# Gated delta-rule layer, then an attention layer with mixture of experts

A Trainium2 kernel in Tile, and a series of changes to it. Each change is traced through the code, then its result is given.

The first layer walks sixteen key heads; each has two sequences of 512 tokens in four chunks and two value units per sequence. TensorE forms the convolution inputs, Gram matrices, merged block inverses and chunk products in PSUM, ScalarE applies the table functions, VectorE and GpSimd do most of the elementwise work, and small per-head matrices pass through DRAM to change layout. The loop prepares the keys of head h + 2 (`keys_pre`, `keys`, `base`) and inverts for head h + 1 while `scan` runs the recurrence of head h; the output projection of head h - 1 is added into `acc` afterwards. Every tag has a fixed number of slots, a slot passes on when the last access to its tile is done, and the framework derives all semaphores from the accesses. The helper `table` chains the table activations so that they issue in program order on ScalarE.

## The inputs

The reference program's inputs, by name, type and shape:

~~~text
L0_attn_x: float32 [2, 512, 256]
L0_attn_rope_cache: float32 [512, 128]
L0_attn_position_ids: int32 [1, 512]
L0_attn_W_qkvz: float32 [256, 12288]
L0_attn_W_ba: float32 [256, 64]
L0_attn_conv_w: float32 [8192, 4]
L0_attn_dt_bias: float32 [32]
L0_attn_A_log: float32 [32]
L0_attn_norm_w: float32 [128]
L0_attn_W_out: float32 [4096, 256]
L0_ffn_w_gate_up: float32 [2048, 256]
L0_ffn_w_proj: float32 [256, 1024]
L1_attn_w_q: float32 [256, 256]
L1_attn_w_k: float32 [256, 64]
L1_attn_w_v: float32 [256, 64]
L1_attn_w_o: float32 [256, 256]
L1_attn_attn_norm_w: float32 [256]
L1_attn_moe_norm_w: float32 [256]
L1_attn_gate_w: float32 [256, 8]
L1_attn_w1: float32 [8, 256, 128]
L1_attn_w3: float32 [8, 256, 128]
L1_attn_w2: float32 [8, 128, 256]
L1_ffn_w1: float32 [1024, 256]
L1_ffn_b1: float32 [1024]
L1_ffn_w2: float32 [256, 1024]
L1_ffn_b2: float32 [256]
~~~

## The kernel

This version passes the check below. Parts that the changes do not touch are left out, as marked.

~~~python
import math
from contextlib import ExitStack, nullcontext
import numpy as np
import concourse.bass as bass
import concourse.tile as tile
from concourse import mybir
from concourse._compat import with_exitstack
F32 = mybir.dt.float32
F32R = mybir.dt.float32r
BF16 = mybir.dt.bfloat16
AF = mybir.ActivationFunctionType
ALU = mybir.AluOpType
AX = mybir.AxisListType
PSUM = bass.MemoryType.PSUM
DRAM = bass.MemoryType.DRAM
P = 128
D = 256
KD = D // P
B = 2
T = 512
N = B * T
HK = 16
HV = 32
NC = T // P
FF0 = 1024
FF1 = 1024
NH = 16
HD = 16
NE = 8
# ... lines 30 to 32 left out
def mm_group(nc, out, pairs):
    last = len(pairs) - 1
    for n, (lhsT, rhs) in enumerate(pairs):
        nc.tensor.matmul(out, lhsT, rhs, start=n == 0, stop=n == last)
def split(nc, hi, lo, src, hi_engine=None, lo_engine=None):
    if hi_engine is None or hi_engine is nc.scalar:
        nc.scalar.copy(hi, src)
    else:
        hi_engine.tensor_copy(hi, src)
    (lo_engine or nc.gpsimd).tensor_tensor(lo, src, hi.bitcast(F32), ALU.subtract)
def mm_split(nc, out, pairs, start=True, stop=True):
    steps = []
    for (ah, al), (bh, bl) in pairs:
        if bl is not None:
            steps.append((ah, bl))
        steps.append((ah, bh))
        if al is not None:
            steps.append((al, bh))
    last = len(steps) - 1
    for n, (lhsT, rhs) in enumerate(steps):
        nc.tensor.matmul(out, lhsT, rhs, start=start and n == 0, stop=stop and n == last)
def rsqrt(g, y, x):
    g.nc.gpsimd.tensor_tensor(y, x, g.half.to_broadcast(list(x.shape)), ALU.pow)
def token_layernorm(g, dst, src):
    nc = g.nc
    nt = src.shape[1]
    st = g.tmp.tile([P, nt, 6], F32, tag="bnst", name="bnst")
    mv = g.tmp.tile([P, nt, 2], F32, tag="bnmv", name="bnmv")
# ... lines 61 to 63 left out
    r = g.tmp.tile([P, nt], F32, tag="bnr", name="bnr")
# ... lines 65 to 69 left out
def channels(g, src, outs, tag="tr", seqs=range(B)):
    nc = g.nc
    for b in seqs:
        for k in range(KD):
            ps = g.psum(tag)
            for c in range(NC):
                nc.tensor.transpose(ps[:, c * P : (c + 1) * P], src[:, b * NC + c, k * P : (k + 1) * P], g.ident)
            outs(k, slice(b * T, (b + 1) * T), ps)
def ternary_groups(g, pool, wT, raw, width, kt):
    nc = g.nc
    for k in range(kt):
        for c0 in range(0, width, T):
            w = min(T, width - c0)
            c = slice(c0, c0 + w)
            def t(name):
                return pool.tile([P, T], BF16, tag=name, name=name)[:, :w]
# ... lines 86 to 98 left out
def ffn0(g, acc, xh, xl, w_gu, w_proj):
    nc, tc = g.nc, g.tc
    nf = FF0 // P
    with tc.tile_pool(name="f0w", bufs=1) as wp, tc.tile_pool(name="f0t", bufs=2) as tp:
        gu_raw = wp.tile([P, KD, 2 * FF0], F32, tag="gu_raw", name="gu_raw")
        pr_raw = wp.tile([P, nf, D], F32, tag="pr_raw", name="pr_raw")
        block = wp.tile([P, P], F32, tag="block", name="block")
        nc.sync.dma_start(out=block, in_=g.block)
        g.block64 = wp.tile([P, P], BF16, tag="blk", name="blk")
# ... lines 108 to 111 left out
        guT = wp.tile([P, KD, 2 * FF0], F32R, tag="guT", name="guT")
        prT = wp.tile([P, nf, D], F32R, tag="prT", name="prT")
        ternary_groups(g, tp, guT, gu_raw, 2 * FF0, KD)
        ternary_groups(g, tp, prT, pr_raw, D, nf)
        for b in range(B):
            t = slice(b * T, (b + 1) * T)
            hh = tp.tile([P, nf, T], F32R, tag="f0h", name="f0h", bufs=1)
            hl = tp.tile([P, nf, T], F32R, tag="f0l", name="f0l", bufs=1)
            tot = g.psum("lv")[0:1, :]
            for f in range(nf):
# ... lines 122 to 125 left out
                h = tp.tile([P, T], F32, tag="f0s", name="f0s")
                nc.scalar.activation(h, pg, AF.Silu)
                nc.vector.tensor_tensor(h, pu, h, ALU.mult)
                split(nc, hh[:, f, :], hl[:, f, :], h)
                sq = tp.tile([P, T], F32, tag="f0q", name="f0q")
                nc.scalar.activation(sq, h, AF.Square)
                nc.tensor.matmul(tot, g.ones[:, 0:1], sq, start=f == 0, stop=f == nf - 1)
            r = tp.tile([1, T], F32, tag="f0r", name="f0r")
# ... lines 134 to 137 left out
            rc = tp.tile([P, NC], F32, tag="f0c", name="f0c")
# ... lines 139 to 146 left out
def gates(g, pool, xh, xl, w_ba, dt_bias, a_log):
    nc, tc = g.nc, g.tc
    nt = B * NC
    def keep(name):
        return pool.tile([P, nt, HV], F32, tag=name, name=name)
    beta, ngc, neg, kd, el = keep("beta"), keep("ngc"), keep("neg"), keep("kd"), keep("el")
    rows = g.dram.tile([B, 2, HV, T], F32, tag="rows", name="rows")
    with tc.tile_pool(name="gt", bufs=1) as tp:
        def t(name):
            return tp.tile([P, nt, HV], F32, tag=name, name=name)
        wba = tp.tile([P, KD, 2 * HV], F32, tag="wba", name="wba")
        nc.sync.dma_start(out=wba, in_=w_ba.rearrange("(k p) n -> p k n", p=P))
        wh = tp.tile([P, KD, 2 * HV], F32R, tag="wbah", name="wbah")
        wl = tp.tile([P, KD, 2 * HV], F32R, tag="wbal", name="wbal")
        split(nc, wh, wl, wba, lo_engine=nc.vector)
        dtb = tp.tile([P, HV], F32, tag="dtb", name="dtb")
        nc.sync.dma_start(out=dtb, in_=dt_bias.partition_broadcast(P))
        na = tp.tile([P, HV], F32, tag="na", name="na")
# ... lines 165 to 173 left out
        upper = tp.tile([P, P], F32, tag="upper", name="upper")
        after = tp.tile([P, P], F32, tag="after", name="after")
        nc.sync.dma_start(out=upper, in_=g.upper)
        nc.sync.dma_start(out=after, in_=g.after)
        def heads(x):
            return x.rearrange("p t (g r) -> p t g r", r=2)
        nc.scalar.activation(heads(beta), bav[:, :, :, 0:2], AF.Exp, scale=-1.0)
        nc.vector.tensor_scalar(beta, beta, 1.0, None, op0=ALU.add)
        nc.vector.reciprocal(beta, beta)
        nc.vector.tensor_tensor(heads(lg), bav[:, :, :, 2:4], dtb.rearrange("p (g r) -> p g r", r=2).unsqueeze(1).to_broadcast([P, nt, HK, 2]), ALU.add)
        nc.vector.tensor_scalar(e, lg, -1.0, None, op0=ALU.mult)
        nc.vector.tensor_tensor(e, e, lg, ALU.min)
# ... lines 186 to 200 left out
        for b in range(B):
            for w, src in ((0, gc), (1, eg)):
                hc = tp.tile([P, HV, NC], F32, tag="hc", name="hc", bufs=2)
# ... lines 204 to 206 left out
                hr = tp.tile([P, P], F32, tag="hr", name="hr", bufs=2)
# ... lines 208 to 210 left out
def delta_rule(g, acc, xh, xl, w_qkvz, w_ba, conv_w, dt_bias, a_log, norm_w, w_out):
    nc, tc = g.nc, g.tc
    U = 2 * NC
    with ExitStack() as st:
        def pool(name, bufs):
            return st.enter_context(tc.tile_pool(name=name, bufs=bufs))
        wp, cp = pool("gw", 1), pool("gc", 1)
        beta, ngc, neg, kd, el, rows = gates(g, cp, xh, xl, w_ba, dt_bias, a_log)
        yp, up = pool("gy", 2), pool("gu", 1)
        conv = cp.tile([P, 64, 4], F32, tag="conv", name="conv")
        nc.sync.dma_start(out=conv, in_=conv_w)
        normw = cp.tile([P, 1], F32, tag="normw", name="normw")
# ... lines 223 to 225 left out
        for n in range(nxt):
            x = cp.tile([P, U, P], F32, tag=f"xt{n}", name=f"xt{n}")
            nc.gpsimd.memset(x, 0.0)
            xts.append(x)
        for n in range(2):
            x = cp.tile([P, U, 64], F32, tag=f"xb{n}", name=f"xb{n}")
            nc.gpsimd.memset(x, 0.0)
            xbs.append(x)
        last = []
        def table(out, in_, func, **kw):
            with ExitStack() as after:
                while last:
                    after.enter_context(tc.issue_after(last.pop()))
                last.append(nc.scalar.activation(out, in_, func, **kw).ins)
        ws = {}
        def load(name, c0, width, bufs):
            hi = wp.tile([P, KD, width], F32R, tag=f"{name}h", name=f"{name}h", bufs=bufs)
            lo = wp.tile([P, KD, width], F32R, tag=f"{name}l", name=f"{name}l", bufs=bufs)
            for c in range(0, width, 2 * P):
                raw = wp.tile([P, KD, 2 * P], F32, tag="raw", name="raw", bufs=2)
                nc.sync.dma_start(out=raw, in_=w_qkvz[:, c0 + c : c0 + c + 2 * P].rearrange("(k p) n -> p k n", p=P))
                split(nc, hi[:, :, c : c + 2 * P], lo[:, :, c : c + 2 * P], raw)
            ws[name] = hi, lo
        def convolved(name, group, b, dst):
            s = slice(b * T + group % 4 * P, b * T + (group % 4 + 1) * P)
            wh, wl = ws[name]
            ps = g.psum("mm")
            mm_split(nc, ps, [((xh[:, k, s], xl[:, k, s]), (wh[:, k, :], wl[:, k, :])) for k in range(KD)])
            tap = conv[:, group, :]
            nc.scalar.activation(dst, ps, AF.Identity, scale=tap[:, 3:4])
            for j in (1, 2, 3):
                nc.vector.scalar_tensor_tensor(dst[:, j:], ps[:, : T - j], tap[:, 3 - j : 4 - j], dst[:, j:], op0=ALU.mult, op1=ALU.add)
# ... lines 258 to 261 left out
        def chunk_rows(src):
            ps = g.psum("tr").rearrange("p (c d) -> p c d", c=NC)
            for c in range(NC):
                nc.tensor.transpose(ps[:, c, :], src[:, c * P : (c + 1) * P], g.ident)
            return ps
        def squares(dst, ps):
            for c in range(NC):
                nc.scalar.activation(ps[:, c, :], ps[:, c, :], AF.Square, accum_out=dst[:, c : c + 1])
        def keys_pre(h):
            seqs = []
            for b in range(B):
                s = Seq()
                s.b, s.h = b, h
                s.k = yp.tile([P, T], F32, tag="k", name="k", bufs=8)
                convolved("wk", HK + h, b, s.k)
                seqs.append(s)
            return seqs
        def weights(h):
            if h + 2 < HK and (h + 2) % 4 == 0:
                load("wk", (HK // 4 + (h + 2) // 4) * 6 * P, T, 1)
            if h % 4 == 0:
                load("wq", h // 4 * 6 * P, T, 1)
            if h % 2 == 0:
                load("wv", (HK // 2 + h // 2) * 6 * P, T, 1)
            load("wz", h * 6 * P + T, 2 * P, 1)
        def keys_norm(h, seqs):
            for s in seqs:
                ps = chunk_rows(s.k)
                s.rows = yp.tile([P, NC, P], F32, tag="krows", name="krows", bufs=6)
                nc.scalar.copy(s.rows, ps)
                s.ss = up.tile([P, NC], F32, tag="kss", name="kss", bufs=6)
                squares(s.ss, ps)
        def keys_decay(h, seqs):
            for s in seqs:
                b = s.b
                cols = slice(b * NC, (b + 1) * NC)
                rk = up.tile([P, NC], F32, tag="rk", name="rk", bufs=2)
                r2 = up.tile([P, NC], F32, tag="r2", name="r2", bufs=2)
                s.rinv = up.tile([P, NC], F32, tag="rinv", name="rinv", bufs=6)
                nc.vector.tensor_scalar(s.ss, s.ss, 1e-6, None, op0=ALU.add)
                rsqrt(g, rk, s.ss)
                nc.vector.tensor_tensor(s.rinv, s.ss, rk, ALU.mult)
                nc.vector.tensor_tensor(r2, rk, rk, ALU.mult)
                s.c = up.tile([P, NC, 2], F32, tag="cc", name="cc", bufs=6)
                s.nc = up.tile([P, NC, 2], F32, tag="ncc", name="ncc", bufs=6)
                s.ckd = up.tile([P, NC, 2], F32, tag="ckd", name="ckd", bufs=6)
                vh = slice(2 * h, 2 * h + 2)
                nc.vector.tensor_tensor(s.c, beta[:, cols, vh], r2.unsqueeze(2).to_broadcast([P, NC, 2]), ALU.mult)
                nc.vector.tensor_scalar(s.nc, s.c, -1.0, None, op0=ALU.mult)
                nc.vector.tensor_tensor(s.ckd, s.c, kd[:, cols, vh], ALU.mult)
                s.units = []
                for r in range(2):
                    u = Unit()
                    u.s, u.r, u.vh = s, r, 2 * h + r
                    u.e = up.tile([P, NC, P], F32, tag="e", name="e", bufs=12)
                    nc.sync.dma_start(out=u.e.rearrange("p c i -> p (c i)"), in_=rows[b, 0, u.vh, :].partition_broadcast(P))
                    nc.gpsimd.affine_select(out=u.e, in_=u.e, pattern=[[0, NC], [1, P]], compare_op=ALU.is_ge, fill=-1e30, base=0, channel_multiplier=-1)
                    for c in range(NC):
                        table(u.e[:, c, :], u.e[:, c, :], AF.Exp, bias=ngc[:, b * NC + c, u.vh : u.vh + 1])
                    s.units.append(u)
                ps = g.psum("mm").rearrange("p (c i) -> p c i", c=NC)
                for c in range(NC):
                    kc = s.k[:, c * P : (c + 1) * P]
                    nc.tensor.matmul(ps[:, c, :], kc, kc, start=True, stop=True)
                s.nt = up.tile([P, U, P], F32, tag="nt", name="nt", bufs=4)
                for u in s.units:
                    for c in range(NC):
                        nc.scalar.activation(s.nt[:, u.r * NC + c, :], ps[:, c, :], AF.Identity, scale=s.nc[:, c, u.r : u.r + 1])
                    n = s.nt[:, u.r * NC : (u.r + 1) * NC, :]
                    nc.gpsimd.tensor_tensor(n, n, u.e, ALU.mult)
        def base_load(seqs):
            scr = g.dram.tile([B, U, 4, 32, 32], F32, tag="scr1", name="scr1", bufs=2)
            for s in seqs:
                for m in range(4):
                    d = slice(32 * m, 32 * m + 32)
                    nc.sync.dma_start(out=scr[s.b, :, m].rearrange("u j i -> j u i"), in_=s.nt[d, :, d])
            nb = up.tile([P, 32, 32], F32, tag="nb", name="nb", bufs=1)
            nc.sync.dma_start(out=nb.rearrange("p j i -> p (j i)"), in_=scr.rearrange("b u m j i -> (b u m) (j i)").unsqueeze(0).to_broadcast([2, 64, 1024]))
            return nb
        def base(nb):
            xc = up.tile([P, 16, 32], F32, tag="xc", name="xc", bufs=1)
            nc.sync.dma_start(out=xc.rearrange("p q i -> p (q i)"), in_=g.eyes)
            tmp = up.tile([P, 16, 32], F32, tag="xtmp", name="xtmp", bufs=1)
            eng = nc.gpsimd
            for j in range(31):
                nq, ni = j // 2 + 1, 31 - j
                t = tmp[:, :nq, :ni]
                eng.tensor_tensor(t, xc[:, :nq, j : j + 1].to_broadcast([P, nq, ni]), nb[:, j : j + 1, j + 1 :].to_broadcast([P, nq, ni]), ALU.mult)
                eng.tensor_tensor(xc[:, :nq, j + 1 :], xc[:, :nq, j + 1 :], t, ALU.add)
            scr = g.dram.tile([B, U, 4, 16, 2, 32], F32, tag="scr2", name="scr2", bufs=2)
            for two in range(2):
                nc.sync.dma_start(out=scr[:, :, :, :, two].rearrange("b u m q i -> (b u m) q i"), in_=xc[64 * two : 64 * two + 64])
            return scr
        def inverse(h, seqs, scr):
            for s in seqs:
                xt = xts[(2 * h + s.b) % nxt]
                x = xbs[s.b]
                for m in range(4):
                    d = slice(32 * m, 32 * m + 32)
                    nc.sync.dma_start(out=xt[d, :, d], in_=scr[s.b, :, m].rearrange("u q two i -> (q two) u i"))
                for m in range(3):
                    d = slice(32 * m, 32 * m + 32)
                    f = slice(32 * (m % 2), 32 * (m % 2) + 32)
                    nc.vector.transpose(x[d, :, f], xt[d, :, d])
                s.xt, s.x = xt, x
            for s in seqs:
                xt, x, nt = s.xt, s.x, s.nt
                s.a = up.tile([P, U, 32], F32, tag="a32", name="a32", bufs=2)
                s.ps = g.psum("lv").rearrange("p (w u i) -> p w u i", w=2, u=U)
                for d in (0, 64):
                    for u in range(U):
                        nc.tensor.matmul(s.ps[d + 32 : d + 64, 0, u, :], nt[d : d + 32, u, d + 32 : d + 64], x[d : d + 32, u, 0:32], start=True, stop=True)
                nc.scalar.copy(s.a[32:64], s.ps[32:64, 0])
                nc.vector.tensor_copy(s.a[96:128], s.ps[96:128, 0])
            for s in seqs:
                xt, x, a = s.xt, s.x, s.a
                for u in range(U):
                    nc.tensor.matmul(s.ps[32:64, 1, u, :], xt[32:64, u, 32:64], a[32:64, u, :], start=True, stop=True)
                for d in (0, 64):
                    for u in range(U):
                        nc.tensor.matmul(s.ps[d : d + 32, 1, u, :], a[d + 32 : d + 64, u, :], xt[d + 32 : d + 64, u, d + 32 : d + 64], start=True, stop=True)
                nc.vector.tensor_copy(x[32:64, :, 0:32], s.ps[32:64, 1])
                nc.scalar.copy(xt[0:32, :, 32:64], s.ps[0:32, 1])
                nc.scalar.copy(xt[64:96, :, 96:128], s.ps[64:96, 1])
            for s in seqs:
                s.a = up.tile([P, U, 64], F32, tag="a64", name="a64", bufs=2)
                s.ps = g.psum("lv").rearrange("p (u i) -> p u i", u=U)
                for u in range(U):
                    nc.tensor.matmul(s.ps[64:128, u, :], s.nt[0:64, u, 64:128], s.x[0:64, u, :], start=True, stop=True)
                nc.scalar.copy(s.a[64:128], s.ps[64:128])
            for s in seqs:
                for u in range(U):
                    nc.tensor.matmul(s.ps[0:64, u, :], s.a[64:128, u, :], s.xt[64:128, u, 64:128], start=True, stop=True)
                nc.vector.tensor_copy(s.xt[0:64, :, 64:128], s.ps[0:64])
        def queries(h, s):
            ps = g.psum("mm").rearrange("p (c i) -> p c i", c=NC)
            for c in range(NC):
                d = slice(c * P, (c + 1) * P)
                nc.tensor.matmul(ps[:, c, :], s.k[:, d], s.q[:, d], start=True, stop=True)
            for u in s.units:
                nc.vector.tensor_tensor(u.e, u.e, ps, ALU.mult)
            ps = chunk_rows(s.q)
            s.qs = up.tile([P, NC], F32, tag="qss", name="qss", bufs=4)
            squares(s.qs, ps)
        def values(u):
            ps = chunk_rows(u.v)
            u.vb = up.tile([P, NC, P], F32, tag="vb", name="vb", bufs=4)
            nc.vector.tensor_tensor(u.vb, ps, u.s.rinv.unsqueeze(2).to_broadcast([P, NC, P]), ALU.mult)
        def scan(s, c):
            t8 = s.b * NC + c
            d = slice(c * P, (c + 1) * P)
            def t2(name, bufs):
                return up.tile([P, 2, P], F32, tag=name, name=name, bufs=bufs)
            def ps4():
                return g.psum("sc").rearrange("p (w r i) -> p w r i", w=2, r=2)
            ps = ps4()
            if c:
                nc.tensor.matmul(ps[:, 0].rearrange("p r i -> p (r i)"), s.k[:, d], s.st.rearrange("p r i -> p (r i)"), start=True, stop=True)
                for u in s.units:
                    x = u.vb[:, c, :]
                    nc.vector.scalar_tensor_tensor(x, ps[:, 0, u.r], neg[:, t8, u.vh : u.vh + 1], x, op0=ALU.mult, op1=ALU.add)
            for u in s.units:
                nc.tensor.matmul(ps[:, 1, u.r], s.xt[:, u.r * NC + c, :], u.vb[:, c, :], start=True, stop=True)
            if c < NC - 1:
                v2 = t2("v2", 2)
                for u in s.units:
                    nc.scalar.activation(v2[:, u.r], ps[:, 1, u.r], AF.Identity, scale=s.ckd[:, c, u.r : u.r + 1])
            v1 = t2("v1", 2)
            for u in s.units:
                nc.scalar.activation(v1[:, u.r], ps[:, 1, u.r], AF.Identity, scale=s.c[:, c, u.r : u.r + 1])
            if c:
                qg = t2("qg", 2)
                nc.sync.dma_start(out=qg, in_=rows[s.b, 1, 2 * s.h : 2 * s.h + 2, d].unsqueeze(0).to_broadcast([P, 2, P]))
                nc.gpsimd.tensor_tensor(qg, qg, s.q[:, d].unsqueeze(1).to_broadcast([P, 2, P]), ALU.mult)
            ps = ps4()
            if c < NC - 1:
                nc.tensor.matmul(ps[:, 1].rearrange("p r i -> p (r i)"), s.rows[:, c, :], v2.rearrange("p r i -> p (r i)"), start=True, stop=True)
            for u in s.units:
                mm_group(nc, ps[:, 0, u.r], ([(s.st[:, u.r], qg[:, u.r])] if c else []) + [(v1[:, u.r], u.e[:, c, :])])
            if c < NC - 1:
                new = t2("st", 4)
                if c:
                    for u in s.units:
                        nc.vector.scalar_tensor_tensor(new[:, u.r], s.st[:, u.r], el[:, t8, u.vh : u.vh + 1], ps[:, 1, u.r], op0=ALU.mult, op1=ALU.add)
                else:
                    nc.vector.tensor_copy(new, ps[:, 1])
                s.st = new
            nc.vector.tensor_tensor(s.z[:, :, d], ps[:, 0], s.z[:, :, d], ALU.mult)
        def finish(h, seqs):
            tot = up.tile([P, B, 2, NC], F32, tag="tot", name="tot", bufs=2)
            for s in seqs:
                for u in s.units:
                    squares(tot[:, s.b, u.r, :], chunk_rows(u.z))
                e = up.tile([P, NC], F32, tag="qe", name="qe", bufs=2)
                nc.vector.tensor_scalar(e, s.qs, 1e-6 * P, 1e-12 * P, op0=ALU.mult, op1=ALU.add)
                nc.vector.scalar_tensor_tensor(tot[:, s.b], tot[:, s.b], 1.0 / P, e.unsqueeze(1).to_broadcast([P, 2, NC]), op0=ALU.mult, op1=ALU.add)
            return tot
        def project(h, seqs, tot):
            f = up.tile([P, B, 2, NC], F32, tag="ftok", name="ftok", bufs=2)
            flat = [x.rearrange("p b r c -> p (b r c)") for x in (f, tot)]
            rsqrt(g, *flat)
            return f
        def output(h, seqs, f):
            for s in seqs:
                for u in s.units:
                    for c2 in range(NC // 2):
                        po = g.psum("tr").rearrange("p (c d) -> p c d", c=2)
                        for c1 in range(2):
                            c = 2 * c2 + c1
                            nc.tensor.matmul(po[:, c1, :], u.z[:, c * P : (c + 1) * P], wo[h][:, u.r, :], start=True, stop=True)
                        for c1 in range(2):
                            c = 2 * c2 + c1
                            a = acc[:, s.b * NC + c, :]
                            nc.vector.scalar_tensor_tensor(a, po[:, c1, :], f[:, s.b, u.r, c : c + 1], a, op0=ALU.mult, op1=ALU.add)
        wo = {}
        def out_weights(h):
            w = yp.tile([P, 2, D], F32, tag="wo", name="wo", bufs=2)
            nc.sync.dma_start(out=w, in_=w_out[h])
            nc.vector.tensor_scalar(w, w, normw, None, op0=ALU.mult)
            wo[h] = w
        def keys(h, seqs):
            keys_norm(h, seqs)
            keys_decay(h, seqs)
            return base_load(seqs)
        def ready(h):
            seqs = heads[h] = keys_pre(h)
            for s in seqs:
                table(s.k, s.k, AF.Silu)
        def solve(h):
            blocks[h] = base(keys(h, heads[h]))
        heads, blocks = {}, {}
        load("wk", HK // 4 * 6 * P, T, 1)
        ready(0)
        weights(0)
        solve(0)
        ready(1)
        solve(1)
        inverse(0, heads[0], blocks[0])
        for h in range(HK):
            cur = heads[h]
            if h + 2 < HK:
                seqs = heads[h + 2] = keys_pre(h + 2)
            for s in cur:
                s.q = yp.tile([P, T], F32, tag="q", name="q", bufs=4)
                convolved("wq", h, s.b, s.q)
                for u in s.units:
                    u.v = yp.tile([P, T], F32, tag="v", name="v", bufs=4)
                    convolved("wv", 2 * HK + u.vh, s.b, u.v)
            if h + 2 < HK:
                for s in seqs:
                    table(s.k, s.k, AF.Silu)
            for s in cur:
                table(s.q, s.q, AF.Silu)
                for u in s.units:
                    table(u.v, u.v, AF.Silu)
            wh, wl = ws["wz"]
            for s in cur:
                t = slice(s.b * T, (s.b + 1) * T)
                s.z = yp.tile([P, 2, T], F32, tag="z", name="z", bufs=4)
                for u in s.units:
                    ps = g.psum("mm")
                    c = slice(u.r * P, (u.r + 1) * P)
                    mm_split(nc, ps, [((wh[:, k, c], wl[:, k, c]), (xh[:, k, t], xl[:, k, t])) for k in range(KD)])
                    u.z = s.z[:, u.r]
                    table(u.z, ps, AF.Silu)
            if h + 1 < HK:
                weights(h + 1)
            if h + 2 < HK:
                nb = keys(h + 2, seqs)
            if h:
                f = project(h - 1, *done)
            out_weights(h)
            for s in cur:
                queries(h, s)
                for u in s.units:
                    values(u)
            if h + 1 < HK:
                inverse(h + 1, heads[h + 1], blocks.pop(h + 1))
            if h + 2 < HK:
                blocks[h + 2] = base(nb)
            for c in range(NC):
                for s in cur:
                    with tc.high_priority(1000):
                        scan(s, c)
            if h:
                output(h - 1, done[0], f)
            done = cur, finish(h, cur)
            del heads[h]
        output(HK - 1, cur, project(HK - 1, *done))
def top2(g, pool, table, index, hm, gw):
    nc = g.nc
    nt = B * NC
    ps = g.psum("mm")[:, : nt * NE].rearrange("p (t e) -> p t e", e=NE)
    for i in range(nt):
        t = slice(i * P, (i + 1) * P)
        mm_split(nc, ps[:, i, :], [((hm[0][:, k, t], hm[1][:, k, t]), (gw[0][:, k, :], gw[1][:, k, :])) for k in range(KD)])
    def te(name):
        return pool.tile([P, nt, NE], F32, tag=name, name=name)
    def t1(name):
        return pool.tile([P, nt], F32, tag=name, name=name)
    def over(x):
        return x.unsqueeze(2).to_broadcast([P, nt, NE])
    p, m, s = te("gp"), t1("gm"), t1("gs")
    nc.vector.tensor_reduce(m, ps, AX.X, ALU.max)
    nc.vector.tensor_tensor(p, ps, over(m), ALU.subtract)
    table(p, p, AF.Exp)
    nc.vector.tensor_reduce(s, p, AX.X, ALU.add)
    nc.vector.reciprocal(s, s)
    nc.vector.tensor_tensor(p, p, over(s), ALU.mult)
    def best(name):
        v, at, one, first = t1(f"{name}v"), te(f"{name}a"), te(f"{name}o"), t1(f"{name}f")
        nc.vector.tensor_reduce(v, p, AX.X, ALU.max)
        nc.vector.tensor_tensor(at, p, over(v), ALU.is_equal)
        nc.vector.scalar_tensor_tensor(at, at, -100.0, index.unsqueeze(1).to_broadcast([P, nt, NE]), op0=ALU.mult, op1=ALU.add)
        nc.vector.tensor_reduce(first, at, AX.X, ALU.min)
        nc.vector.tensor_tensor(one, at, over(first), ALU.is_equal)
        return v, one
    v1, o1 = best("t")
    nc.vector.scalar_tensor_tensor(p, o1, -2.0, p, op0=ALU.mult, op1=ALU.add)
    v2, o2 = best("u")
    nc.vector.tensor_tensor(s, v1, v2, ALU.add)
    nc.vector.reciprocal(s, s)
    for v, o in ((v1, o1), (v2, o2)):
        nc.vector.tensor_tensor(v, v, s, ALU.mult)
        nc.vector.tensor_tensor(o, o, over(v), ALU.mult)
    c = pool.tile([P, NE, nt], F32, tag="gc", name="gcw")
    nc.vector.tensor_tensor(c.rearrange("p e t -> p t e"), o1, o2, ALU.add)
    pt = g.psum("mm")[: nt * NE, :P]
    nc.tensor.transpose(pt, c.rearrange("p e t -> p (e t)"), g.ident)
    cs = pool.tile([nt * NE, P], F32, tag="gcs", name="gcs")
    nc.vector.tensor_copy(cs, pt)
    rows = g.dram.tile([NE, N], F32, tag="erows", name="erows")
    nc.sync.dma_start(out=rows.rearrange("e (t p) -> (e t) p", p=P), in_=cs)
    return rows
def layer1(g, out, acc, a):
    nc, tc = g.nc, g.tc
    nt, nf = B * NC, FF1 // P
    with ExitStack() as st:
        def pool(name, bufs=1, stack=st, **kw):
            return stack.enter_context(tc.tile_pool(name=name, bufs=bufs, **kw))
        wp, cp, sp = pool("l1w"), pool("l1"), pool("l1s", 2)
        last = []
        def table(out, in_, func, **kw):
            with tc.issue_after(last.pop()) if last else nullcontext():
                last.append(nc.scalar.activation(out, in_, func, **kw).ins)
        def const(name):
            c = wp.tile([P, CONSTS[name].shape[1]], F32, tag=name, name=name)
            nc.sync.dma_start(out=c, in_=getattr(g, name))
            return c
        def column(name, src, k):
            c = wp.tile([P, k], F32, tag=name, name=name)
            nc.sync.dma_start(out=c, in_=src.rearrange("(k p) -> p k", p=P))
            return c
        def loaded(pool, name, src, shape):
            hi = pool.tile([P, *shape], F32R, tag=f"{name}h", name=f"{name}h")
            lo = pool.tile([P, *shape], F32R, tag=f"{name}l", name=f"{name}l")
            for n in range(shape[0]):
                raw = pool.tile([P, *shape[1:]], F32, tag=f"{name}r", name=f"{name}r", bufs=2)
                nc.sync.dma_start(out=raw, in_=src(n))
                split(nc, hi[:, n], lo[:, n], raw)
            return hi, lo
        def ternary_whole(dst, src, kt, width):
            n = kt * width
            raw = wp.tile([P, kt, width], F32, tag="x2", name="tw")
            nc.sync.dma_start(out=raw, in_=src.rearrange("(k p) n -> p k n", p=P))
            f = raw.rearrange("p a b -> p (a b)")
            ab = wp.tile([P, n], BF16, tag="twa", name="twa")
            s = sp.tile([P, 1], F32, tag="tws", name="tws")
# ... lines 630 to 632 left out
            hi = sp.tile([P, 1], F32, tag="twh", name="twh")
            lo = sp.tile([P, 1], F32, tag="twl", name="twl")
# ... lines 635 to 638 left out
        f1 = wp.tile([P, KD, FF1], F32R, tag="f1", name="f1")
        f2 = wp.tile([P, nf, D], F32R, tag="f2", name="f2")
        ternary_whole(f1, a["f1"], KD, FF1)
        ternary_whole(f2, a["f2"], nf, D)
        wqkv = wp.tile([P, KD, D + 8 * HD], F32, tag="wqkv", name="wqkv")
        nc.sync.dma_start(out=wqkv, in_=a["w_qkv"].rearrange("(k p) n -> p k n", p=P))
        anw = column("anw", a["anorm_w"], KD)
        wqh = wp.tile([P, KD, D + 8 * HD], F32R, tag="wqh", name="wqh")
        wql = wp.tile([P, KD, D + 8 * HD], F32R, tag="wql", name="wql")
# ... lines 648 to 653 left out
        b2s = wp.tile([P, D], F32, tag="b2s", name="b2s")
# ... lines 655 to 658 left out
        cmask = wp.tile([P, P], BF16, tag="cmask", name="cmask")
        nc.vector.tensor_copy(cmask, below)
        identb = wp.tile([P, P], BF16, tag="identb", name="identb")
        nc.vector.tensor_copy(identb, g.ident)
        xn = cp.tile([P, nt, D], F32, tag="xn1", name="xn1")
        xh = cp.tile([P, KD, N], F32R, tag="xh1", name="xh1")
        xl = cp.tile([P, KD, N], F32R, tag="xl1", name="xl1")
        at = st.enter_context(ExitStack())
        ap = pool("l1a", 1, at)
        qs = [ap.tile([P, NH // 2, T], F32R, tag=f"qs{b}", name=f"qs{b}") for b in range(B)]
        ks = [ap.tile([P, 2, 4, T], F32R, tag=f"ks{b}", name=f"ks{b}") for b in range(B)]
        v = ap.tile([P, nt, 4, 32], F32, tag="v", name="v")
# ... lines 671 to 678 left out
        for n in range(2):
            q3 = qp.tile([P, NH, 64], F32R, tag=f"q3{n}", name=f"q3{n}")
            k3 = qp.tile([P, 4, 2, 64], F32R, tag=f"k3{n}", name=f"k3{n}")
# ... lines 682 to 686 left out
        def normed(b):
# ... lines 688 to 691 left out
            r = sp.tile([P, NC], F32, tag="rms1", name="rms1")
# ... lines 693 to 696 left out
            ar = qp.tile([P, NC, 2, 8], F32, tag="ar", name="ar", bufs=2)
# ... lines 698 to 702 left out
        def qkv(b, c, r, ar):
# ... lines 704 to 711 left out
            xc = qp.tile([P, nh, 8, 2], F32, tag="xc", name="xc", bufs=2)
            xs = qp.tile([P, nh, 8, 2], F32, tag="xs", name="xs", bufs=2)
# ... lines 714 to 739 left out
        def ffn1(n):
            w = 2 * P
            t = slice(n * w, (n + 1) * w)
            hh = cp.tile([P, nf, w], F32R, tag="f1h", name="f1h")
            hl = cp.tile([P, nf, w], F32R, tag="f1l", name="f1l")
            for f in range(0, nf, 2):
                ps = g.psum("mm").rearrange("p (f t) -> p f t", f=2)
                h = sp.tile([P, 2, w], F32, tag="f1g", name="f1g")
# ... lines 748 to 750 left out
                for k2 in range(2):
                    table(h[:, k2, :], ps[:, k2, :], AF.Gelu, bias=b1s[:, f + k2 : f + k2 + 1])
                split(nc, hh[:, f : f + 2, :], hl[:, f : f + 2, :], h, hi_engine=nc.gpsimd, lo_engine=nc.vector)
            ps = g.psum("mm").rearrange("p (c d) -> p c d", c=2)
# ... lines 755 to 759 left out
        def maxima(b, kv):
            m = aq.tile([P, NC, 4], F32, tag="m", name="m")
            mp = aq.tile([P, NC, 4, 2], F32R, tag="mp", name="mp")
# ... lines 763 to 773 left out
            mt = aq.tile([8, T], F32R, tag="mt", name="mt")
# ... lines 775 to 779 left out
        def attention(b, kv, ao):
            po = g.psum("sc")
            for j in range(NC):
                w = T - j * P
                per = T // w
                e = aq.tile([P, 4, T], F32, tag="e1", name="e1")[:, :, :w]
                for h0 in range(0, 4, per):
                    ps = g.psum("tr")[:, : per * w].rearrange("p (h t) -> p h t", h=per)
                    for h4 in range(h0, h0 + per):
                        nc.tensor.matmul(ps[:, h4 - h0, :], ks[b][:, h4 % 2, kv, j * P : (j + 1) * P], qs[b][:, 2 * kv + h4 // 2, j * P :], start=h4 == h0, stop=False)
                    nc.tensor.matmul(ps[:, :, :P], identb, cmask.unsqueeze(1).to_broadcast([P, per, P]), start=False, stop=True)
                    table(e[:, h0 : h0 + per, :], ps, AF.Exp)
                for h4 in range(4):
                    nc.tensor.matmul(po[32 * h4 : 32 * h4 + 32, j * P :], v[:, b * NC + j, kv, :], e[:, h4, :], start=j == 0, stop=j == NC - 1)
            os = aq.tile([P, T], F32, tag="os", name="os")
# ... lines 795 to 798 left out
            rs = aq.tile([P, NC, 4], F32, tag="rs", name="rs")
# ... lines 800 to 803 left out
        def attended(b, ao):
            aoh = aq.tile([P, KD, T], F32R, tag="aoh", name="aoh", bufs=1)
            aol = aq.tile([P, KD, T], F32R, tag="aol", name="aol", bufs=1)
# ... lines 807 to 824 left out
        x2 = wp.tile([P, nt, D], F32, tag="x2", name="x2")
# ... lines 826 to 829 left out
        aos = [aq.tile([P, NC, D], F32, tag="ao", name="ao") for b in range(B)]
# ... lines 831 to 844 left out
        r2 = sp.tile([P, nt], F32, tag="rms", name="rms")
        for i in range(nt):
            j = sp.tile([P, D], F32, tag="junk", name="junk")
# ... lines 848 to 851 left out
        mh = mp.tile([P, KD, N], F32R, tag="mh", name="mh")
        ml = mp.tile([P, KD, N], F32R, tag="ml", name="ml")
# ... lines 854 to 856 left out
        def weighted(k, t, ps):
            nc.scalar.activation(mh[:, k, t], ps, AF.Identity, scale=mnw[:, k : k + 1])
            nc.vector.scalar_tensor_tensor(ml[:, k, t], ps, mnw[:, k : k + 1], mh[:, k, t].bitcast(F32), op0=ALU.mult, op1=ALU.subtract)
        channels(g, hm, weighted, "mm")
        rows = top2(g, mp, table, index, (mh, ml), (gwh, gwl))
        ffn1(2)
        ffn1(3)
        for b in range(B):
# ... lines 865 to 867 left out
            for e in range(NE):
                cw = mq.tile([P, T], F32, tag="cw", name="cw")
# ... lines 870 to 873 left out
                x = mq.tile([P, T], F32, tag="f1g", name="ea")
                table(x, pg, AF.Silu)
                nc.vector.tensor_tensor(x, pu, x, ALU.mult)
                nc.gpsimd.tensor_tensor(x, x, cw, ALU.mult)
                ah = mq.tile([P, T], F32R, tag="eh", name="eh")
                al = mq.tile([P, T], F32R, tag="el", name="el")
                split(nc, ah, al, x, lo_engine=nc.vector)
                for c in range(NC):
                    d = slice(c * P, (c + 1) * P)
                    mm_split(nc, pos[c // 2][:, c % 2, :], [((ah[:, d], al[:, d]), (w2h[:, e, :], w2l[:, e, :]))], start=e == 0 and c % 2 == 0, stop=e == NE - 1 and c % 2 == 1)
            for c in range(NC):
                i = b * NC + c
                o = mq.tile([P, D], F32, tag="o", name="o")
# ... lines 887 to 889 left out
def tile_two_layers(ctx: ExitStack, tc: tile.TileContext, a, out):
# ... lines 891 to 893 left out
    cp = ctx.enter_context(tc.tile_pool(name="const", bufs=1))
    xp = ctx.enter_context(tc.tile_pool(name="acts", bufs=1))
    g.tmp = ctx.enter_context(tc.tile_pool(name="tmp", bufs=2))
    g.dram = ctx.enter_context(tc.tile_pool(name="dram", bufs=1, space=DRAM))
    nt = B * NC
    acc = xp.tile([P, nt, D], F32, tag="acc", name="acc")
    nc.sync.dma_start(out=acc, in_=a["x"].rearrange("(t p) d -> p t d", p=P))
    at, first = 0, sum(c.shape[1] for n, c in CONSTS.items() if n in FIRST)
    allc = cp.tile([P, first], F32, tag="allc", name="allc")
# ... lines 903 to 907 left out
    for n, v in (("eps5", 1e-5), ("eps6", 1e-6), ("eps_f32", float(np.finfo(np.float32).eps)), ("one", 1.0), ("half", -0.5)):
        c = cp.tile([P, 1], F32, tag=n, name=n)
        nc.vector.memset(c, v)
        setattr(g, n, c)
    pp = ctx.enter_context(tc.tile_pool(name="psum", bufs=2, space=PSUM))
    g.psum = lambda tag: pp.tile([P, T], F32, tag=tag, name=tag, bufs=2)
    with tc.tile_pool(name="split", bufs=1) as hp:
        xh = hp.tile([P, KD, N], F32R, tag="xh", name="xh")
        xl = hp.tile([P, KD, N], F32R, tag="xl", name="xl")
        with tc.tile_pool(name="ln0", bufs=1) as lp:
            xn = lp.tile([P, nt, D], F32, tag="xn0", name="xn0")
# ... lines 919 to 941 left out
def _rope():
    half = HD // 2
    inv = (np.float32(1.0) / np.float32(10000.0) ** (np.arange(half, dtype=np.float32) / np.float32(half))).astype(np.float32)
    ang = np.arange(T, dtype=np.float32)[:, None] * inv[None, :]
    t = np.stack([np.cos(ang), np.sin(ang)])
    return t.reshape(2, NC, P, half).transpose(2, 0, 1, 3).reshape(P, -1)
CONSTS = _consts()
FIRST = ("ident", "ones")
def _layout(x):
    f = np.ascontiguousarray
    out = {
        "x": np.asarray(x["L0_attn_x"]).reshape(N, D),
        "consts": np.concatenate(list(CONSTS.values()), 1),
        "w_qkvz": x["L0_attn_W_qkvz"],
        "w_ba": x["L0_attn_W_ba"],
        "conv_w": np.asarray(x["L0_attn_conv_w"]).reshape(64, P, 4).transpose(1, 0, 2),
        "dt_bias": x["L0_attn_dt_bias"],
        "a_log": x["L0_attn_A_log"],
        "norm_w": x["L0_attn_norm_w"],
        "w_out": np.asarray(x["L0_attn_W_out"]).reshape(HK, 2, P, D).transpose(0, 2, 1, 3),
        "w_gu": np.asarray(x["L0_ffn_w_gate_up"]).T,
        "w_proj": np.asarray(x["L0_ffn_w_proj"]).T,
        "w_qkv": np.concatenate([np.asarray(x[f"L1_attn_w_{n}"]) for n in "qkv"], 1),
        "w_o": x["L1_attn_w_o"],
        "anorm_w": x["L1_attn_attn_norm_w"],
        "mnorm_w": x["L1_attn_moe_norm_w"],
        "gate_w": x["L1_attn_gate_w"],
        "w1": x["L1_attn_w1"],
        "w3": x["L1_attn_w3"],
        "w2": x["L1_attn_w2"],
        "f1": np.asarray(x["L1_ffn_w1"]).T,
        "b1": x["L1_ffn_b1"],
        "f2": np.asarray(x["L1_ffn_w2"]).T,
        "b2": x["L1_ffn_b2"],
    }
    return {n: f(np.asarray(v)) for n, v in out.items()}
def kernel(**inputs):
    import concourse.bacc as _bacc
    from concourse.bass_utils import run_bass_kernel_spmd as _run
    nc = _bacc.Bacc("TRN2", target_bir_lowering=False, num_devices=1, dynamic_dma_scratch_size=1024)
    arrays, args = {}, {}
    for name, v in _layout(inputs).items():
        arrays[f"in_{name}"] = v
        args[name] = nc.dram_tensor(f"in_{name}", v.shape, mybir.dt.from_np(v.dtype), kind="ExternalInput").ap()
    out = nc.dram_tensor("out_0", (N, D), F32, kind="ExternalOutput").ap()
    with tile.TileContext(nc, schedule_with_timeline_sim=True) as tc:
        tile_two_layers(tc, args, out)
    r = _run(nc, [arrays], core_ids=[0])
    y = r.results[0]["out_0"]
    return np.ascontiguousarray(y.reshape(B, T, D))
~~~

## The check

Each version is built for the chip and then run in the instruction-level simulator with its race detector on. The run must end, and the outputs must be finite and agree with the reference within bounds. A version can fail by a data race (a PSUM bank conflict among them), a semaphore race, a deadlock, NaN or inf, wrong values, a read of memory that it has not written, or a refusal by the build. The simulator fills memory that was never written with NaN and refuses most reads of bytes that still belong to an earlier tile. Tile gives a tile its slot at its first write; tiles of one tag take their slots in the order in which the code first writes them, while other ready work may be reordered; a deadlock over slots is found when the kernel is built.

## Change 1, to the kernel above

~~~diff
--- before.py
+++ after.py
@@ -277,8 +277,8 @@
                 seqs.append(s)
             return seqs
         def weights(h):
-            if h + 2 < HK and (h + 2) % 4 == 0:
-                load("wk", (HK // 4 + (h + 2) // 4) * 6 * P, T, 1)
+            if h + 1 < HK and (h + 1) % 4 == 0:
+                load("wk", (HK // 4 + (h + 1) // 4) * 6 * P, T, 1)
             if h % 4 == 0:
                 load("wq", h // 4 * 6 * P, T, 1)
             if h % 2 == 0:
@@ -302,9 +302,9 @@
                 rsqrt(g, rk, s.ss)
                 nc.vector.tensor_tensor(s.rinv, s.ss, rk, ALU.mult)
                 nc.vector.tensor_tensor(r2, rk, rk, ALU.mult)
-                s.c = up.tile([P, NC, 2], F32, tag="cc", name="cc", bufs=6)
-                s.nc = up.tile([P, NC, 2], F32, tag="ncc", name="ncc", bufs=6)
-                s.ckd = up.tile([P, NC, 2], F32, tag="ckd", name="ckd", bufs=6)
+                s.c = up.tile([P, NC, 2], F32, tag="cc", name="cc", bufs=4)
+                s.nc = up.tile([P, NC, 2], F32, tag="ncc", name="ncc", bufs=4)
+                s.ckd = up.tile([P, NC, 2], F32, tag="ckd", name="ckd", bufs=4)
                 vh = slice(2 * h, 2 * h + 2)
                 nc.vector.tensor_tensor(s.c, beta[:, cols, vh], r2.unsqueeze(2).to_broadcast([P, NC, 2]), ALU.mult)
                 nc.vector.tensor_scalar(s.nc, s.c, -1.0, None, op0=ALU.mult)
@@ -313,7 +313,7 @@
                 for r in range(2):
                     u = Unit()
                     u.s, u.r, u.vh = s, r, 2 * h + r
-                    u.e = up.tile([P, NC, P], F32, tag="e", name="e", bufs=12)
+                    u.e = up.tile([P, NC, P], F32, tag="e", name="e", bufs=8)
                     nc.sync.dma_start(out=u.e.rearrange("p c i -> p (c i)"), in_=rows[b, 0, u.vh, :].partition_broadcast(P))
                     nc.gpsimd.affine_select(out=u.e, in_=u.e, pattern=[[0, NC], [1, P]], compare_op=ALU.is_ge, fill=-1e30, base=0, channel_multiplier=-1)
                     for c in range(NC):
@@ -323,7 +323,7 @@
                 for c in range(NC):
                     kc = s.k[:, c * P : (c + 1) * P]
                     nc.tensor.matmul(ps[:, c, :], kc, kc, start=True, stop=True)
-                s.nt = up.tile([P, U, P], F32, tag="nt", name="nt", bufs=4)
+                s.nt = up.tile([P, U, P], F32, tag="nt", name="nt", bufs=2)
                 for u in s.units:
                     for c in range(NC):
                         nc.scalar.activation(s.nt[:, u.r * NC + c, :], ps[:, c, :], AF.Identity, scale=s.nc[:, c, u.r : u.r + 1])
@@ -338,7 +338,7 @@
             nb = up.tile([P, 32, 32], F32, tag="nb", name="nb", bufs=1)
             nc.sync.dma_start(out=nb.rearrange("p j i -> p (j i)"), in_=scr.rearrange("b u m j i -> (b u m) (j i)").unsqueeze(0).to_broadcast([2, 64, 1024]))
             return nb
-        def base(nb):
+        def base(nb, n):
             xc = up.tile([P, 16, 32], F32, tag="xc", name="xc", bufs=1)
             nc.sync.dma_start(out=xc.rearrange("p q i -> p (q i)"), in_=g.eyes)
             tmp = up.tile([P, 16, 32], F32, tag="xtmp", name="xtmp", bufs=1)
@@ -430,7 +430,7 @@
             for u in s.units:
                 nc.scalar.activation(v1[:, u.r], ps[:, 1, u.r], AF.Identity, scale=s.c[:, c, u.r : u.r + 1])
             if c:
-                qg = t2("qg", 2)
+                qg = t2("qg", 4)
                 nc.sync.dma_start(out=qg, in_=rows[s.b, 1, 2 * s.h : 2 * s.h + 2, d].unsqueeze(0).to_broadcast([P, 2, P]))
                 nc.gpsimd.tensor_tensor(qg, qg, s.q[:, d].unsqueeze(1).to_broadcast([P, 2, P]), ALU.mult)
             ps = ps4()
@@ -483,32 +483,25 @@
             keys_norm(h, seqs)
             keys_decay(h, seqs)
             return base_load(seqs)
-        def ready(h):
-            seqs = heads[h] = keys_pre(h)
-            for s in seqs:
-                table(s.k, s.k, AF.Silu)
-        def solve(h):
-            blocks[h] = base(keys(h, heads[h]))
-        heads, blocks = {}, {}
         load("wk", HK // 4 * 6 * P, T, 1)
-        ready(0)
+        cur = keys_pre(0)
         weights(0)
-        solve(0)
-        ready(1)
-        solve(1)
-        inverse(0, heads[0], blocks[0])
+        for s in cur:
+            table(s.k, s.k, AF.Silu)
+        scr = base(keys(0, cur), 0)
+        inverse(0, cur, scr)
         for h in range(HK):
-            cur = heads[h]
-            if h + 2 < HK:
-                seqs = heads[h + 2] = keys_pre(h + 2)
+            more = h + 1 < HK
+            if more:
+                nxt_seqs = keys_pre(h + 1)
             for s in cur:
                 s.q = yp.tile([P, T], F32, tag="q", name="q", bufs=4)
                 convolved("wq", h, s.b, s.q)
                 for u in s.units:
                     u.v = yp.tile([P, T], F32, tag="v", name="v", bufs=4)
                     convolved("wv", 2 * HK + u.vh, s.b, u.v)
-            if h + 2 < HK:
-                for s in seqs:
+            if more:
+                for s in nxt_seqs:
                     table(s.k, s.k, AF.Silu)
             for s in cur:
                 table(s.q, s.q, AF.Silu)
@@ -524,10 +517,9 @@
                     mm_split(nc, ps, [((wh[:, k, c], wl[:, k, c]), (xh[:, k, t], xl[:, k, t])) for k in range(KD)])
                     u.z = s.z[:, u.r]
                     table(u.z, ps, AF.Silu)
-            if h + 1 < HK:
+            if more:
                 weights(h + 1)
-            if h + 2 < HK:
-                nb = keys(h + 2, seqs)
+                nb = keys(h + 1, nxt_seqs)
             if h:
                 f = project(h - 1, *done)
             out_weights(h)
@@ -535,10 +527,8 @@
                 queries(h, s)
                 for u in s.units:
                     values(u)
-            if h + 1 < HK:
-                inverse(h + 1, heads[h + 1], blocks.pop(h + 1))
-            if h + 2 < HK:
-                blocks[h + 2] = base(nb)
+            if more:
+                scr = base(nb, h + 1)
             for c in range(NC):
                 for s in cur:
                     with tc.high_priority(1000):
@@ -546,7 +536,9 @@
             if h:
                 output(h - 1, done[0], f)
             done = cur, finish(h, cur)
-            del heads[h]
+            if more:
+                inverse(h + 1, nxt_seqs, scr)
+                cur = nxt_seqs
         output(HK - 1, cur, project(HK - 1, *done))
 def top2(g, pool, table, index, hm, gw):
     nc = g.nc
@@ -978,7 +970,7 @@
 def kernel(**inputs):
     import concourse.bacc as _bacc
     from concourse.bass_utils import run_bass_kernel_spmd as _run
-    nc = _bacc.Bacc("TRN2", target_bir_lowering=False, num_devices=1, dynamic_dma_scratch_size=1024)
+    nc = _bacc.Bacc("TRN2", target_bir_lowering=False, num_devices=1, dynamic_dma_scratch_size=2048)
     arrays, args = {}, {}
     for name, v in _layout(inputs).items():
         arrays[f"in_{name}"] = v
~~~

The change shortens the look-ahead over heads from two to one, moves `inverse` after `finish`, shifts the `wk` load in `weights`, resizes `cc`, `ncc`, `ckd`, `e`, `nt` and `qg`, and doubles the DMA scratch. Two things are to be checked: whether `ws["wk"]` holds the right group at every `keys_pre(h + 1)`, and whether each resized tag covers the tiles live when `keys(h + 1)` first writes it.

In iteration h the line `nxt_seqs = keys_pre(h + 1)` stands above `weights(h + 1)`, so the last call before it is `weights(h)`. That call tests `(h + 1) % 4 == 0` and loads group `(h + 1) // 4`. Heads 0 to 3 use the first load. `weights(3)` runs in iteration 2 after `keys_pre(3)` and brings group 1 for heads 4 to 7; `weights(7)` and `weights(11)` serve heads 8 to 15. Each head finds its own group.

A head makes two tiles each of `cc`, `ncc`, `ckd` and `nt`, and four of `e`. Head h - 1 last reads `cc`, `ckd` and `e` in the `scan` calls of iteration h - 1, so heads h and h + 1 need four, four and eight slots. `ncc` is last read inside its own `keys_decay`. `nt` of head h is last read by its `inverse`, which closes iteration h - 1, so two slots serve. `qg` only gains slots. Each release stands before the write that needs it, and `e` and `nt` free 16 KiB per partition, against 2 KiB for `qg` and 1024 bytes of scratch.

Verdict: it passes the check.

Result: the version passed the check.

## Change 2, on top of change 1

~~~diff
--- before.py
+++ after.py
@@ -289,7 +289,7 @@
                 ps = chunk_rows(s.k)
                 s.rows = yp.tile([P, NC, P], F32, tag="krows", name="krows", bufs=6)
                 nc.scalar.copy(s.rows, ps)
-                s.ss = up.tile([P, NC], F32, tag="kss", name="kss", bufs=6)
+                s.ss = up.tile([P, NC], F32, tag="kss", name="kss", bufs=4)
                 squares(s.ss, ps)
         def keys_decay(h, seqs):
             for s in seqs:
@@ -297,7 +297,7 @@
                 cols = slice(b * NC, (b + 1) * NC)
                 rk = up.tile([P, NC], F32, tag="rk", name="rk", bufs=2)
                 r2 = up.tile([P, NC], F32, tag="r2", name="r2", bufs=2)
-                s.rinv = up.tile([P, NC], F32, tag="rinv", name="rinv", bufs=6)
+                s.rinv = up.tile([P, NC], F32, tag="rinv", name="rinv", bufs=4)
                 nc.vector.tensor_scalar(s.ss, s.ss, 1e-6, None, op0=ALU.add)
                 rsqrt(g, rk, s.ss)
                 nc.vector.tensor_tensor(s.rinv, s.ss, rk, ALU.mult)
~~~

The change lowers the slots of `kss` and of `rinv` from six to four. Two things are to be checked: whether the `rinv` slots that `keys_decay(h + 1)` takes are released by reads that do not wait on that call, and whether each `kss` tile has had its last read in `keys_decay` before `squares` writes a later head's tile into its slot.

`keys_decay(h + 1)` runs in iteration h and takes two `rinv` slots. With four slots the holders are heads h - 1 and h, two tiles each, and the oldest pair is asked for. Its last readers are the `values(u)` calls of head h - 1, in iteration h - 1. Those need `u.v`, which is convolved and passed to `table` in that same iteration, a `tr` bank, and a `vb` slot. Four `vb` slots hold one head, and the earlier head's are freed by its `scan` calls in iteration h - 2. All of this stands in the code before `keys_decay(h + 1)`, so the wait points only backwards and no circle can form.

`squares(s.ss, ps)` in `keys_norm` writes two `kss` tiles per head. The same head's `keys_decay` adds 1e-6 in place, feeds `rsqrt`, and reads the tile last in `nc.vector.tensor_tensor(s.rinv, s.ss, rk, ALU.mult)`. `keys` calls `keys_norm` and then `keys_decay`, so both earlier heads' `kss` reads precede `keys_norm(h + 1)`. Two heads fit in four slots, and each value is read before its slot changes hands.

Verdict: it passes the check.

Result: the version passed the check.

## Change 3, to the kernel above

~~~diff
--- before.py
+++ after.py
@@ -302,9 +302,9 @@
                 rsqrt(g, rk, s.ss)
                 nc.vector.tensor_tensor(s.rinv, s.ss, rk, ALU.mult)
                 nc.vector.tensor_tensor(r2, rk, rk, ALU.mult)
-                s.c = up.tile([P, NC, 2], F32, tag="cc", name="cc", bufs=6)
-                s.nc = up.tile([P, NC, 2], F32, tag="ncc", name="ncc", bufs=6)
-                s.ckd = up.tile([P, NC, 2], F32, tag="ckd", name="ckd", bufs=6)
+                s.c = up.tile([P, NC, 2], F32, tag="cc", name="cc", bufs=4)
+                s.nc = up.tile([P, NC, 2], F32, tag="ncc", name="ncc", bufs=4)
+                s.ckd = up.tile([P, NC, 2], F32, tag="ckd", name="ckd", bufs=4)
                 vh = slice(2 * h, 2 * h + 2)
                 nc.vector.tensor_tensor(s.c, beta[:, cols, vh], r2.unsqueeze(2).to_broadcast([P, NC, 2]), ALU.mult)
                 nc.vector.tensor_scalar(s.nc, s.c, -1.0, None, op0=ALU.mult)
~~~

The change lowers the slots of `cc`, `ncc` and `ckd` from six to four. Two things are to be checked: whether the PSUM tiles of tag `mm` that `keys_decay(h + 2)` fills can be released without waiting for `queries(h)` or `scan` of head `h`, and whether `keys_decay(h + 2)` can get `cc` and `ckd` slots given which heads' `scan` calls have still to read theirs.

`g.psum("mm")` has two slots, each a full bank of 512 fp32 per partition. `keys_decay(2)`, in iteration 0, opens one per sequence, and its matmuls need only `s.k`, so both fill. Their reader is the activation into `s.nt` with `scale=s.nc[:, c, u.r : u.r + 1]`, and `s.nc` is computed from `s.c`. Neither bank is released until head 2 has its `cc` tiles. `queries(0)` opens its `mm` tile later in the code, so it stands behind both.

The prologue's `solve(0)` and `solve(1)` have already taken two `cc` tiles each: four of four. Head 0's are freed by its last `scan`, c = 3, which reads `s.c` for `v1`. `v1` has two slots, filled at c = 0 for both sequences and freed by the matmul on `(v1[:, u.r], u.e[:, c, :])`. That `u.e` must first be multiplied in `queries(0)`, which waits for `mm`. The circle is closed: `cc`, `scan`, `queries`, `mm`, `s.nc`, `cc`.

`ckd` is short in the same way, but its write reads `s.c` and so comes second. `ncc` is freed inside `keys_decay`. Nothing can advance.

Verdict: it deadlocks.

Result: the version deadlocked.

~~~text
DeadlockException: Deadlock detected!
Tile wkh_2589 (needed by I-2593, InstTensorCopy from kernel.py::39) is waiting for a slot of tag 'wkh' (without tag= or offset=, a tile's tag is its name) of pool 'gw' (bufs=1); all of that tag's slots are held by wkh_1056.
Tile qg_2334 (needed by I-2335, InstDMACopy from kernel.py::434) is waiting for a slot of tag 'qg' (without tag= or offset=, a tile's tag is its name) of pool 'gu' (bufs=2); all of that tag's slots are held by qg_2284, qg_2309.
Tile e_2652 (needed by I-2653, InstDMACopy from kernel.py::317) is waiting for a slot of tag 'e' (without tag= or offset=, a tile's tag is its name) of pool 'gu' (bufs=12); all of that tag's slots are held by e_1155, e_1164, e_1202, e_1211, e_1378, e_1387, e_1425, e_1434, e_1867, e_1876, e_1914, e_1923.
[cut]
~~~

## Change 4, to the kernel above

~~~diff
--- before.py
+++ after.py
@@ -289,7 +289,7 @@
                 ps = chunk_rows(s.k)
                 s.rows = yp.tile([P, NC, P], F32, tag="krows", name="krows", bufs=6)
                 nc.scalar.copy(s.rows, ps)
-                s.ss = up.tile([P, NC], F32, tag="kss", name="kss", bufs=6)
+                s.ss = up.tile([P, NC], F32, tag="kss", name="kss", bufs=4)
                 squares(s.ss, ps)
         def keys_decay(h, seqs):
             for s in seqs:
@@ -297,7 +297,7 @@
                 cols = slice(b * NC, (b + 1) * NC)
                 rk = up.tile([P, NC], F32, tag="rk", name="rk", bufs=2)
                 r2 = up.tile([P, NC], F32, tag="r2", name="r2", bufs=2)
-                s.rinv = up.tile([P, NC], F32, tag="rinv", name="rinv", bufs=6)
+                s.rinv = up.tile([P, NC], F32, tag="rinv", name="rinv", bufs=4)
                 nc.vector.tensor_scalar(s.ss, s.ss, 1e-6, None, op0=ALU.add)
                 rsqrt(g, rk, s.ss)
                 nc.vector.tensor_tensor(s.rinv, s.ss, rk, ALU.mult)
~~~

The change lowers the slots of `kss` and of `rinv` from six to four. Two things are to be checked: whether `values` of head `h` can make its last read of `rinv` without waiting on the `rinv` write in `keys_decay(h + 2)`, and whether every `kss` tile is finished with before `squares` in `keys_norm` needs its slot for a later head.

In iteration h, `keys(h + 2, seqs)` stands before the `values(u)` calls of head h, and the four `rinv` slots then belong to heads h and h + 1. So the new write to `s.rinv` waits for a read that comes later in the code. That read needs `u.v`, a `vb` slot freed by the `scan` calls of head h - 1, and a `tr` bank. In iteration h the `tr` tiles ahead of it come from `keys_norm(h + 2)` and `queries(h)`, whose copies and `squares` never touch `rinv`, and from earlier `values(u)` calls of the same head, which read only its own `rinv`. In `keys_decay(h + 2)` the chain `rk`, `r2`, `s.c`, `s.nc`, `s.nt` bypasses `s.rinv` too, so the `mm` banks come free. `rk` has one slot for each sequence. `values` of head h runs and frees the pair.

A `kss` tile is last read by `nc.vector.tensor_tensor(s.rinv, s.ss, rk, ALU.mult)`. At `keys_norm(h + 2)` the four slots hold heads h and h + 1. Head h's product stands in `keys_decay(h)`, called in iteration h - 2 or the prologue; where it waits, it waits for `values` of head h - 2, also earlier code. Both `kss` slots are free in time.

Verdict: it passes the check.

Result: the version passed the check.

## Change 5, on top of change 2

~~~diff
--- before.py
+++ after.py
@@ -277,8 +277,8 @@
                 seqs.append(s)
             return seqs
         def weights(h):
-            if h + 1 < HK and (h + 1) % 4 == 0:
-                load("wk", (HK // 4 + (h + 1) // 4) * 6 * P, T, 1)
+            if h + 2 < HK and (h + 2) % 4 == 0:
+                load("wk", (HK // 4 + (h + 2) // 4) * 6 * P, T, 1)
             if h % 4 == 0:
                 load("wq", h // 4 * 6 * P, T, 1)
             if h % 2 == 0:
@@ -323,7 +323,7 @@
                 for c in range(NC):
                     kc = s.k[:, c * P : (c + 1) * P]
                     nc.tensor.matmul(ps[:, c, :], kc, kc, start=True, stop=True)
-                s.nt = up.tile([P, U, P], F32, tag="nt", name="nt", bufs=2)
+                s.nt = up.tile([P, U, P], F32, tag="nt", name="nt", bufs=4)
                 for u in s.units:
                     for c in range(NC):
                         nc.scalar.activation(s.nt[:, u.r * NC + c, :], ps[:, c, :], AF.Identity, scale=s.nc[:, c, u.r : u.r + 1])
~~~

The change makes `weights` load `wk` on the test `(h + 2) % 4 == 0`, with the group index computed from `h + 2`, and raises `nt` from two slots to four. Two things are to be checked: whether the two added `nt` slots fit in SBUF, and whether `ws["wk"]` holds the group of head `h + 1` whenever the loop calls `keys_pre(h + 1)`.

An `nt` tile is `[P, U, P]` in F32, 4 KiB per partition, so two more take 8 KiB. The printed kernel also holds four `nt` slots, with twelve `e` slots of 2 KiB. The version it starts from has eight `e` slots, 8 KiB fewer, and adds only 2 KiB for `qg` and 1024 bytes of scratch. The four `nt` slots fit, and extra slots add no wait.

In iteration h, `keys_pre(h + 1)` runs first and `weights(h + 1)` after it. `weights(2)` is therefore called in iteration 1, where `(h + 2) % 4` is 0 for its argument 2, and loads the columns from `(4 + 1) * 768 = 3840` into `ws["wk"]`. Iteration 2 then begins with `keys_pre(3)`. Head 3 belongs to group 0, whose columns start at `4 * 768 = 3072`, but `convolved("wk", HK + h, b, s.k)` takes whatever `ws["wk"]` names, which is now group 1.

`weights(6)` and `weights(10)` do the same to heads 7 and 11. All these reads are ordered after complete writes, so nothing stops the kernel: three heads are computed from the wrong key weights and their outputs are added into `acc`.

Verdict: it gives wrong values.

Result: the version gave wrong values.

~~~text
output 0 (2, 512, 256): relative error 2.123e-01 (under 2e-2 is asked for); farthest at (1, 485, 182): -122.51029205322266 for 253.20603942871094
~~~

## Change 6, to the kernel above

~~~diff
--- before.py
+++ after.py
@@ -277,8 +277,8 @@
                 seqs.append(s)
             return seqs
         def weights(h):
-            if h + 2 < HK and (h + 2) % 4 == 0:
-                load("wk", (HK // 4 + (h + 2) // 4) * 6 * P, T, 1)
+            if h + 1 < HK and (h + 1) % 4 == 0:
+                load("wk", (HK // 4 + (h + 1) // 4) * 6 * P, T, 1)
             if h % 4 == 0:
                 load("wq", h // 4 * 6 * P, T, 1)
             if h % 2 == 0:
~~~

The change makes `weights` load `wk` on the test `(h + 1) % 4 == 0`, with the group index computed from `h + 1`. Two things are to be checked: whether `ws["wk"]` holds the group of head `h + 2` at every `keys_pre(h + 2)`, and whether the single slots of `wkh` and `wkl` are released by the earlier `convolved` calls before each new `load` writes them.

The prologue calls `ready(0)`, `weights(0)` and `ready(1)`, and iteration h calls `keys_pre(h + 2)` at its top and `weights(h + 1)` further down. The last `weights` call before `keys_pre(h + 2)` is thus `weights(h)`. For head 4 that is iteration 2, after `weights(2)`. The test now gives `(2 + 1) % 4 = 3`, so nothing was loaded, and `ws["wk"]` still names the first load at column `4 * 768 = 3072`. Head 4 belongs to group 1, at column `5 * 768 = 3840`. That load happens in `weights(3)`, later in iteration 2, after `convolved` has read the old tiles. Heads 8 and 12 miss theirs likewise, because `weights(7)` and `weights(11)` follow `keys_pre(8)` and `keys_pre(12)`.

`wkh` and `wkl` have one slot each. The first pair is last read by `keys_pre(4)`, which stands before `weights(3)`, and the later pairs by `keys_pre(8)` and `keys_pre(12)`, before `weights(7)` and `weights(11)`. Each release precedes the next `load`, so no slot is stuck and no read races. Three heads simply get the previous group's key weights, and their outputs in `acc` are wrong.

Verdict: it gives wrong values.

Result: the version gave wrong values.

~~~text
output 0 (2, 512, 256): relative error 2.038e-01 (under 2e-2 is asked for); farthest at (0, 28, 149): -158.44509887695312 for 197.94039916992188
~~~
